# A change to a kernel

A Trainium2 kernel in Tile for eight cores. Each change is traced through the code before it is run; then its result is given, and at the end why.

## The inputs

From the reference program:

~~~python
kernel_name = 'mk_xattn_ffn_d1_seqx_r8_b32f87'
~~~

The reference program's inputs, by name, type and shape, before any split over the cores:

~~~text
x: bfloat16 [16, 128, 256]
ctx_2048: bfloat16 [16, 128, 256]
L0_xattn_time_decay: bfloat16 [256]
L0_xattn_time_first: bfloat16 [256]
L0_ffn_Wg: bfloat16 [16, 256]
L0_ffn_W1: bfloat16 [16, 176, 256]
L0_ffn_W3: bfloat16 [16, 176, 256]
L0_ffn_W2: bfloat16 [16, 256, 176]
L0_ffn_Ws1: bfloat16 [352, 256]
L0_ffn_Ws3: bfloat16 [352, 256]
L0_ffn_Ws2: bfloat16 [256, 352]
~~~

## The kernel

This version passes the check below.

~~~python
import concourse.bass as bass
import concourse.tile as tile
from concourse import mybir
from concourse.masks import make_identity
F32 = mybir.dt.float32
BF16 = mybir.dt.bfloat16
U32 = mybir.dt.uint32
ALU = mybir.AluOpType
ACT = mybir.ActivationFunctionType
AX = mybir.AxisListType
EIGHT = ("core_a", "core_b", "hbm")
GROUPS = [list(range(8))]
CLAMP = 2.0e17
def input_shard_spec():
    return {
        "x": (EIGHT, None, None),
        "ctx_2048": (EIGHT, None, None),
        "L0_ffn_W1": (EIGHT, None, None),
        "L0_ffn_W3": (EIGHT, None, None),
        "L0_ffn_W2": (EIGHT, None, None),
        "L0_ffn_Ws1": (EIGHT, None),
        "L0_ffn_Ws3": (EIGHT, None),
        "L0_ffn_Ws2": (None, EIGHT),
    }
def kernel(tc, ins, outs):
    nc = tc.nc
    with (
        tc.sbuf_pool(name="const", bufs=1) as const,
        tc.sbuf_pool(name="hp", bufs=3) as hp,
        tc.psum_pool(name="ph", bufs=2) as ph,
        tc.psum_pool(name="pm", bufs=2) as pm,
        tc.psum_pool(name="pacc", bufs=2) as pacc,
        tc.manual_schedule(),
    ):
        body(tc, nc, ins, outs[0], const, hp, ph, pm, pacc)
def body(tc, nc, ins, out, const, hp, ph, pm, pacc):
    V, S, G, T = nc.vector, nc.scalar, nc.gpsimd, nc.tensor
    x, ctx = ins["x"], ins["ctx_2048"]
    def sb(shape, dt, name):
        return const.tile(shape, dt, name=name)
    def sb2(shape, dt, name):
        return [const.tile(shape, dt, name=f"{name}{b}") for b in range(2)]
    xt = sb2([128, 256], BF16, "xt")
    ct = sb2([128, 256], BF16, "ct")
    wn = [sb([128, 3, 256], BF16, "w1n"), sb([128, 3, 256], BF16, "w3n")]
    wsn = [sb([44, 256], BF16, "ws1n"), sb([44, 256], BF16, "ws3n")]
    w2n = sb([128, 2, 396], BF16, "w2n")
    ws2 = sb([128, 2, 44], BF16, "ws2")
    tdf = sb([128, 2, 2], BF16, "tdf")
    wgn = sb([16, 256], BF16, "wgn")
    flat = [ins[n].rearrange("e i d -> (e i) d") for n in ("L0_ffn_W1", "L0_ffn_W3")]
    nc.sync.dma_start(out=xt[0][:], in_=x[0])
    for w in range(2):
        nc.scalar.dma_start(out=wn[w][:, 0:2, :], in_=flat[w][0:256].rearrange("(t p) d -> p t d", p=128))
    S.preload_act_table_set("natural_log_exp_and_others")
    with nc.allow_non_contiguous_dma("small vectors"):
        G.dma_start(out=tdf[:, 0, :], in_=ins["L0_xattn_time_decay"].rearrange("(h p) -> p h", p=128))
    nc.sync.dma_start(out=xt[1][:], in_=x[1])
    nc.sync.dma_start(out=ct[0][:], in_=ctx[0])
    for w in range(2):
        nc.sync.dma_start(out=wn[w][0:96, 2, :], in_=flat[w][256:352])
    nc.sync.dma_start(out=wsn[0][:], in_=ins["L0_ffn_Ws1"][:])
    nc.sync.dma_start(out=wsn[1][:], in_=ins["L0_ffn_Ws3"][:])
    nc.sync.dma_start(out=ct[1][:], in_=ctx[1])
    nc.sync.dma_start(out=w2n[:, :, 0:176], in_=ins["L0_ffn_W2"][0].rearrange("(k p) i -> p k i", p=128))
    nc.sync.dma_start(out=w2n[:, :, 192:368], in_=ins["L0_ffn_W2"][1].rearrange("(k p) i -> p k i", p=128))
    with nc.allow_non_contiguous_dma("small vectors"):
        nc.sync.dma_start(out=ws2[:], in_=ins["L0_ffn_Ws2"].rearrange("(k p) i -> p k i", p=128))
    nc.sync.dma_start(out=wgn[:], in_=ins["L0_ffn_Wg"][:])
    wl = [sb([128, 512], BF16, "wl0"), sb([128, 512], BF16, "wl1"), sb([128, 560], BF16, "wl2")]
    w2l = [sb([128, 512], BF16, "w2l0"), sb([128, 256], BF16, "w2l1")]
    d2l = sb([12, 256], BF16, "d2l")
    g13 = [sb([128, 8, 512], BF16, "g13a"), sb([128, 8, 512], BF16, "g13b"), sb([128, 8, 560], BF16, "g13c")]
    g2 = [sb([128, 8, 512], BF16, "g2a"), sb([128, 8, 256], BF16, "g2b")]
    gd = sb([96, 256], BF16, "gd")
    every = [sb([128, 8, 256], BF16, "every0"), sb([128, 8, 128], BF16, "every1"), sb([128, 8, 128], BF16, "every2")]
    pieces = [(g13[0], wl[0]), (g13[1], wl[1]), (g13[2], wl[2]), (g2[0], w2l[0]), (g2[1], w2l[1]), (gd, d2l)]
    epst = sb([128, 1], F32, "epst")
    G.memset(epst[:], 1e-5)
    idf = sb([128, 128], F32, "idf")
    make_identity(nc, idf[:])
    idb = sb([128, 128], BF16, "idb")
    G.tensor_copy(idb[:], idf[:])
    with nc.allow_non_contiguous_dma("small vectors"):
        G.dma_start(out=tdf[:, 1, :], in_=ins["L0_xattn_time_first"].rearrange("(h p) -> p h", p=128))
    with tc.collective(
        replica_groups=GROUPS, shared_outs=[p[0][:] for p in pieces] + [e[:] for e in every], sems=9
    ) as cc:
        rest(tc, nc, out, cc, locals())
def rest(tc, nc, out, cc, env):
    const, hp, ph, pm, pacc = (env[k] for k in ("const", "hp", "ph", "pm", "pacc"))
    V, S, G, T, sb, sb2 = (env[k] for k in ("V", "S", "G", "T", "sb", "sb2"))
    xt, ct, wn, wsn, w2n, ws2, tdf, wgn = (env[k] for k in ("xt", "ct", "wn", "wsn", "w2n", "ws2", "tdf", "wgn"))
    wl, w2l, d2l, g13, g2, gd, every, pieces = (env[k] for k in ("wl", "w2l", "d2l", "g13", "g2", "gd", "every", "pieces"))
    epst, idf, idb = (env[k] for k in ("epst", "idf", "idb"))
    neghalf = sb([128, 1], F32, "neghalf")
    G.memset(neghalf[:], -0.5)
    g8 = sb([128, 2, 8], F32, "g8")
    dl = sb2([128, 2, 128], F32, "dl")
    E = sb2([128, 2, 128], BF16, "E")
    A = sb2([128, 2, 128], F32, "A")
    B = sb2([128, 2, 128], F32, "B")
    for b in range(2):
        G.memset(dl[b][:, :, 0:1], 0.0)
        G.memset(E[b][:, :, 0:1], 1.0)
        G.memset(A[b][:, :, 0:1], 0.0)
        G.memset(B[b][:, :, 0:1], 0.0)
    G.memset(g8[:], -3.0e38)
    iota4 = sb([128, 16, 4], F32, "iota4")
    G.iota(iota4[:], pattern=[[1, 16], [0, 4]], base=0, channel_multiplier=0, allow_small_or_imprecise_dtypes=True)
    st = sb2([128, 6], F32, "st")
    mv = sb2([128, 2], F32, "mv")
    rs = sb2([128, 1], F32, "rs")
    kt = sb2([128, 256], F32, "kt")
    v = sb2([128, 2, 128], BF16, "v")
    wv = sb([128, 2], F32, "wv")
    nwv = sb([128, 2], F32, "nwv")
    uv = sb([128, 2], F32, "uv")
    kp = [None, None]
    vp = [None, None]
    wlv = [t[:, 0:512].rearrange("p (k w c) -> p k w c", k=2, w=2) for t in wl]
    wld = wl[2][:, 512:560].rearrange("p (k w c) -> p k w c", k=2, w=2)
    for b in range(2):
        V.bn_stats(st[b][:], xt[b][:])
        V.bn_aggr(mv[b][:], st[b][:])
        S.activation(rs[b][:], mv[b][:, 1:2], ACT.Ln, bias=epst[:])
        S.activation(rs[b][:], rs[b][:], ACT.Exp, scale=-0.5)
        V.tensor_scalar(kt[b][:], xt[b][:], mv[b][:, 0:1], rs[b][:], ALU.subtract, ALU.mult)
        if b == 0:
            S.activation(nwv[:], tdf[:, 0, :], ACT.Exp)
    V.tensor_scalar(wv[:], nwv[:], -1.0, None, ALU.mult)
    V.tensor_copy(uv[:], tdf[:, 1, :])
    def centre(b):
        kp[b] = pacc.tile([128, 2, 128], F32, name="kp", tag="acc")
        for h in range(2):
            T.transpose(kp[b][:, h, :], kt[b][:, h * 128 : (h + 1) * 128], idf[:])
    def vtrans(b):
        vp[b] = pm.tile([128, 2, 128], BF16, name="vp", tag="m")
        for h in range(2):
            T.transpose(vp[b][:, h, :], ct[b][:, h * 128 : (h + 1) * 128], idb[:])
    pwa = ph.tile([128, 2, 2, 256], BF16, name="pwa", tag="h1")
    pwb = ph.tile([128, 2, 2, 140], BF16, name="pwb", tag="h3")
    for t in range(2):
        for w in range(2):
            for k in range(2):
                T.transpose(pwa[:, k, w, t * 128 : (t + 1) * 128], wn[w][:, t, k * 128 : (k + 1) * 128], idb[:])
        if t == 0:
            centre(0)
    S.copy(wlv[0], pwa[:, :, :, 0:128])
    vtrans(0)
    centre(1)
    for w in range(2):
        for k in range(2):
            T.transpose(pwb[:, k, w, 0:96], wn[w][0:96, 2, k * 128 : (k + 1) * 128], idb[0:96, 0:96])
            T.transpose(pwb[:, k, w, 96:140], wsn[w][:, k * 128 : (k + 1) * 128], idb[0:44, 0:44])
    vtrans(1)
    wgt = sb([128, 2, 16], F32, "wgt")
    S.copy(v[0][:], vp[0][:])
    S.copy(wlv[1][:, :, :, 0:48], pwa[:, :, :, 128:176])
    S.copy(wlv[1][:, :, :, 64:128], pwa[:, :, :, 176:240])
    S.copy(wlv[1][:, :, :, 48:64], pwb[:, :, :, 96:112])
    sent = [0]
    def send(n):
        for _ in range(n):
            i = sent[0]
            sent[0] += 1
            dst, src = pieces[i]
            pat = "R p f -> S p R f" if i < 5 else "R p f -> S (R p) f"
            inc = cc.remote_dma_broadcast_einops(dst[:], src[:], remote_sem=cc.sems[i], repeat=pat)
            cc.wait_inc(cc.sems[i], inc, acquire=[dst[:]])
    send(1)
    P = sb2([128, 2, 128], F32, "P")
    X1 = sb2([128, 2, 128], BF16, "X1")
    X2 = sb2([128, 2, 128], BF16, "X2")
    e2v = sb2([128, 2, 128], BF16, "e2v")
    Ev = sb2([128, 2, 128], F32, "Ev")
    D = sb2([128, 2, 128], F32, "D")
    y = sb2([128, 2, 128], F32, "y")
    yp = [None, None]
    x1 = sb2([128, 256], F32, "x1")
    xn = sb2([128, 256], F32, "xn")
    xnt = sb2([128, 2, 128], BF16, "xnt")
    xnf = sb2([128, 2, 128], F32, "xnf")
    def wkv_max(b):
        for h in range(2):
            V.tensor_tensor_scan(P[b][:, h, :], wv[:, h : h + 1].to_broadcast([128, 128]), kp[b][:, h, :], -1.0e38, ALU.add, ALU.max)
        for h in range(2):
            V.tensor_tensor(dl[b][:, h, 1:], kp[b][:, h, 1:], P[b][:, h, :-1], ALU.subtract)
    def wkv_exp(b, which):
        for i in which:
            for h in range(2):
                if i == 0:
                    S.activation(X2[b][:, h, :], dl[b][:, h, :], ACT.Exp, bias=nwv[:, h : h + 1])
                elif i == 1:
                    S.activation(X1[b][:, h, :], dl[b][:, h, :], ACT.Exp, bias=wv[:, h : h + 1], scale=-1.0)
                else:
                    S.activation(E[b][:, h, 1:], dl[b][:, h, 1:], ACT.Exp, bias=uv[:, h : h + 1])
    def wkv_min(b):
        V.tensor_scalar(X2[b][:], X2[b][:], 1.0, None, ALU.min)
        V.tensor_tensor(e2v[b][:], X2[b][:], v[b][:], ALU.mult)
        V.tensor_scalar(X1[b][:], X1[b][:], 1.0, None, ALU.min)
    def wkv_scan(b, dst, add, halves=(0, 1)):
        for h in halves:
            V.tensor_tensor_scan(dst[b][:, h, 1:], X1[b][:, h, 0:127], add[b][:, h, 0:127], 0.0, ALU.mult, ALU.add)
    def wkv_den(b):
        V.tensor_scalar(E[b][:, :, 1:], E[b][:, :, 1:], CLAMP, None, ALU.min)
        V.tensor_tensor(D[b][:], B[b][:], E[b][:], ALU.add)
        G.tensor_tensor(Ev[b][:], E[b][:], v[b][:], ALU.mult)
        S.activation(D[b][:], D[b][:], ACT.Ln)
        S.activation(D[b][:], D[b][:], ACT.Exp, scale=-1.0)
    def wkv_y(b):
        for h in range(2):
            V.tensor_tensor(A[b][:, h], A[b][:, h], Ev[b][:, h], ALU.add)
        yp[b] = pm.tile([128, 256], F32, name="yp", tag="m")
        T.matmul(yp[b][:], idb[:], xt[b][:], start=True, stop=False)
        for h in range(2):
            V.tensor_tensor(y[b][:, h], A[b][:, h], D[b][:, h], ALU.mult)
            T.matmul(yp[b][:, h * 128 : (h + 1) * 128], y[b][:, h, :], idf[:], is_transpose=True, start=False, stop=(h == 1))
    st2 = sb2([128, 2, 6], F32, "st2")
    def ln2_stats(b):
        for h in range(2):
            V.bn_stats(st2[b][:, h], yp[b][:, h * 128 : (h + 1) * 128])
        V.bn_aggr(mv[b][:], st2[b][:])
        if b == 0:
            S.activation(rs[b][:], mv[b][:, 1:2], ACT.Ln, bias=epst[:])
            S.activation(rs[b][:], rs[b][:], ACT.Exp, scale=-0.5)
        else:
            G.tensor_scalar(rs[b][:], mv[b][:, 1:2], 1e-5, None, ALU.add)
            G.tensor_tensor(rs[b][:], rs[b][:], neghalf[:], ALU.pow)
    xp = [None, None]
    def ln2(b):
        xp[b] = pm.tile([128, 2, 128], F32, name="xp", tag="m")
        for h in range(2):
            c = slice(h * 128, (h + 1) * 128)
            V.tensor_scalar(xn[b][:, c], yp[b][:, c], mv[b][:, 0:1], rs[b][:], ALU.subtract, ALU.mult)
            T.transpose(xp[b][:, h, :], xn[b][:, c], idf[:])
    def ln2_out(b):
        V.tensor_copy(xnt[b][:, 0], xp[b][:, 0])
        if b == 0:
            V.tensor_copy(xnt[b][:, 1], xp[b][:, 1])
        else:
            S.copy(xnt[b][:, 1], xp[b][:, 1])
        S.copy(xnf[b][:], xp[b][:])
    def keep(b):
        S.copy(x1[b][:], yp[b][:])
    def fill(n):
        for _ in range(n):
            T.matmul(warm[:], idb[:], wl[0][:, 0:256], start=True, stop=True)
    G.tensor_copy(
        w2n[:, :, 0:384].rearrange("p k (g c) -> p k g c", c=192)[:, :, :, 176:192],
        ws2[:, :, 0:32].rearrange("p k (g c) -> p k g c", c=16),
    )
    G.tensor_copy(w2n[:, :, 384:396], ws2[:, :, 32:44])
    pw2 = ph.tile([128, 4, 256], BF16, name="pw2", tag="h1")
    for t in range(4):
        n = 128 if t < 3 else 12
        for k in range(2):
            T.transpose(pw2[0:n, t, k * 128 : (k + 1) * 128], w2n[:, k, t * 128 : t * 128 + n], idb[:])
    pg = ph.tile([128, 2, 16], BF16, name="pg", tag="h3")
    for k in range(2):
        T.transpose(pg[:, k, :], wgn[:, k * 128 : (k + 1) * 128], idb[0:16, 0:16])
    warm = pacc.tile([128, 256], F32, name="warm", tag="acc")
    wkv_max(0)
    wkv_exp(0, (0, 1, 2))
    wkv_max(1)
    send(1)
    fill(12)
    wkv_exp(1, (0, 1))
    wkv_min(0)
    wkv_scan(0, B, X2)
    wkv_den(0)
    wkv_scan(0, A, e2v)
    S.copy(v[1][:], vp[1][:])
    wkv_exp(1, (2,))
    wkv_y(0)
    fill(14)
    S.copy(wlv[2][:, :, :, 0:16], pwa[:, :, :, 240:256])
    S.copy(wlv[2][:, :, :, 16:112], pwb[:, :, :, 0:96])
    S.copy(wlv[2][:, :, :, 112:128], pwb[:, :, :, 112:128])
    S.copy(wld, pwb[:, :, :, 128:140])
    S.copy(w2l[0][:], pw2[:, 0:2, :].rearrange("p t c -> p (t c)"))
    wkv_min(1)
    wkv_scan(1, B, X2, (0,))
    ln2_stats(0)
    S.copy(w2l[1][:], pw2[:, 2, :])
    S.copy(d2l[:], pw2[0:12, 3, :])
    S.copy(wgt[:], pg[:])
    send(1)
    wkv_scan(1, B, X2, (1,))
    wkv_den(1)
    send(3)
    S.preload_act_table_set("silu_and_others")
    ln2(0)
    wkv_scan(1, A, e2v)
    ln2_out(0)
    CB = sb([128, 2, 16, 128], BF16, "CB")
    cdram = nc.dram_tensor("cdram", [32, 128], BF16)
    cT = sb([32, 128], BF16, "cT")
    def gate_logits():
        lp = pm.tile([128, 2, 16], F32, name="lp", tag="m")
        for b in range(2):
            for k in range(2):
                T.matmul(lp[:, b, :], xnf[b][:, k, :], wgt[:, k, :], start=(k == 0), stop=(k == 1))
        return lp
    def gate(lp):
        B16 = [128, 2, 16]
        mx = sb([128, 2], F32, "mx")
        V.tensor_reduce(mx[:], lp[:], AX.X, ALU.max)
        yield
        ls = sb(B16, F32, "ls")
        V.tensor_tensor(ls[:], lp[:], mx[:].unsqueeze(2).to_broadcast(B16), ALU.subtract)
        th = sb(B16, F32, "th")
        S.activation(th[:], ls[:], ACT.Tanh, scale=0.5)
        yield
        V.tensor_reduce(g8[:, :, 0:4], ls[:].rearrange("p b (g c) -> p b g c", c=4), AX.X, ALU.max)
        m8 = sb([128, 2, 8], F32, "m8")
        i8 = sb([128, 2, 8], U32, "i8")
        den = sb(B16, F32, "den")
        V.tensor_scalar(den[:], th[:], -1.0, 1.0, ALU.mult, ALU.add)
        yield
        for b in range(2):
            V.max(m8[:, b], g8[:, b])
        V.reciprocal(den[:], den[:])
        yield
        for b in range(2):
            V.max_index(i8[:, b], m8[:, b], g8[:, b])
        ex = sb(B16, F32, "ex")
        V.scalar_tensor_tensor(ex[:], th[:], 1.0, den[:], ALU.add, ALU.mult)
        yield
        fi = sb([128, 2, 8], F32, "fi")
        V.tensor_copy(fi[:], i8[:])
        sm = sb([128, 2], F32, "sm")
        V.tensor_reduce(sm[:], ex[:], AX.X, ALU.add)
        yield
        oh = sb([128, 2, 4, 2], F32, "oh")
        V.tensor_tensor(
            oh[:], iota4[:, 0:4, 0:2].unsqueeze(1).to_broadcast([128, 2, 4, 2]),
            fi[:, :, 0:2].unsqueeze(2).to_broadcast([128, 2, 4, 2]), ALU.is_equal)
        V.reciprocal(sm[:], sm[:])
        yield
        gm = sb([128, 2, 4], F32, "gm")
        V.tensor_reduce(gm[:], oh[:], AX.X, ALU.add)
        V.tensor_tensor(ex[:], ex[:], sm[:].unsqueeze(2).to_broadcast(B16), ALU.mult)
        yield
        V.tensor_scalar(gm[:], gm[:], 1.0, 1.0e30, ALU.subtract, ALU.mult)
        yield
        ml = sb(B16, F32, "ml")
        V.tensor_tensor(
            ml[:].rearrange("p b (g c) -> p b g c", c=4), ls[:].rearrange("p b (g c) -> p b g c", c=4),
            gm[:].unsqueeze(3).to_broadcast([128, 2, 4, 4]), ALU.add)
        yield
        m8b = sb([128, 2, 8], F32, "m8b")
        i8b = sb([128, 2, 8], U32, "i8b")
        for b in range(2):
            V.max(m8b[:, b], ml[:, b])
        yield
        for b in range(2):
            V.max_index(i8b[:, b], m8b[:, b], ml[:, b])
        yield
        fib = sb([128, 2, 8], F32, "fib")
        V.tensor_copy(fib[:], i8b[:])
        yield
        ohb = sb([128, 2, 16, 4], F32, "ohb")
        for b in range(2):
            V.tensor_tensor(ohb[:, b], iota4[:], fib[:, b, 0:4].unsqueeze(1).to_broadcast([128, 16, 4]), ALU.is_equal)
        yield
        sel = sb(B16, F32, "sel")
        V.tensor_reduce(sel[:], ohb[:], AX.X, ALU.add)
        yield
        V.tensor_tensor(cb[:], ex[:], sel[:], ALU.mult)
        yield
    cb = sb([128, 2, 16], BF16, "cb")
    def spread():
        cp = pm.tile([32, 128], BF16, name="cp", tag="m")
        T.transpose(cp[:], cb[:].rearrange("p b e -> p (b e)"), idb[:])
        S.copy(cT[:], cp[:])
        nc.sync.dma_start(out=cdram[:], in_=cT[:])
        for b in range(2):
            nc.sync.dma_start(
                out=CB[:, b].rearrange("p e t -> p (e t)"),
                in_=cdram[b * 16 : (b + 1) * 16].rearrange("e t -> (e t)").partition_broadcast(128),
            )
    gd13 = sb([128, 2, 2, 96], BF16, "gd13")
    H = sb2([128, 25, 128], BF16, "H")
    groups = [(j, q) for j in range(3) for q in range(2)] + [(3, 0)]
    pp = {}
    def mm1(b, gi):
        j, q = groups[gi]
        n, rows = (4, 128) if j < 3 else (1, 96)
        p1 = ph.tile([128, 4, 128], F32, name="p1", tag="h1")
        p3 = ph.tile([128, 4, 128], F32, name="p3", tag="h3")
        pp[b, gi] = p1, p3
        for w in range(2):
            for i in range(n):
                for k in range(2):
                    if j < 3:
                        lhs = g13[j][:, q * 4 + i, (k * 2 + w) * 128 : (k * 2 + w + 1) * 128]
                    else:
                        lhs = gd13[:, k, w, :]
                    T.matmul(pp[b, gi][w][0:rows, i, :], lhs, xnt[b][:, k, :], start=(k == 0), stop=(k == 1))
    def ew1(b, gi, via_act=False):
        j, q = groups[gi]
        n, rows = (4, 128) if j < 3 else (1, 96)
        p1, p3 = (p[0:rows, 0:n, :] for p in pp.pop((b, gi)))
        s = hp.tile([128, 4, 128], BF16, name="s")[0:rows, 0:n, :]
        S.activation(s, p1, ACT.Silu)
        if via_act:
            t = hp.tile([128, 4, 128], BF16, name="h3s")[0:rows, 0:n, :]
            S.copy(t, p3)
            p3 = t
        V.tensor_tensor(H[b][0:rows, gi * 4 : gi * 4 + n, :], s, p3, ALU.mult)
    def scale(b, gi, eng):
        j, q = groups[gi]
        rsl = slice(q * 4, q * 4 + 4)
        cv = CB[:, b].rearrange("p (r e) t -> p r e t", e=2)
        hh = H[b][:, gi * 4 : gi * 4 + 4, :] if j < 3 else None
        parts = {0: [(0, 128, 0)], 1: [(0, 48, 0), (64, 128, 1)], 2: [(0, 112, 1)], 3: []}[j]
        for lo, hi, e in parts:
            eng.tensor_tensor(hh[lo:hi], hh[lo:hi], cv[lo:hi, rsl, e, :], ALU.mult)
    acc = [None, None]
    def stage2(b, gi, d0=0, d1=256):
        j, q = groups[gi]
        n, rows = (4, 128) if j < 3 else (1, 96)
        if acc[b] is None:
            acc[b] = pacc.tile([128, 256], F32, name="acc", tag="acc")
        for i in range(n):
            r = q * 4 + i
            rhs = gd[:, d0:d1] if j == 3 else (
                g2[0][:, r, j * 256 + d0 : j * 256 + d1] if j < 2 else g2[1][:, r, d0:d1])
            T.matmul(acc[b][:, d0:d1], H[b][0:rows, gi * 4 + i, :], rhs, start=(gi == 0 and i == 0), stop=(j == 3))
    osb = sb2([128, 256], BF16, "osb")
    ov = out.rearrange("(r b) t d -> b t r d", b=2)
    def finish(i, b, d0, d1):
        V.tensor_tensor(osb[b][:, d0:d1], acc[b][:, d0:d1], x1[b][:, d0:d1], ALU.add)
        inc = cc.remote_dma_broadcast_einops(every[i][:], osb[b][:, d0:d1], remote_sem=cc.sems[6 + i], repeat="R p f -> S p R f")
        cc.wait_inc(cc.sems[6 + i], inc, acquire=[every[i][:]])
        nc.sync.dma_start(out=ov[b][:, :, d0:d1], in_=every[i][:])
    mm1(0, 0)
    wkv_y(1)
    mm1(0, 1)
    ln2_stats(1)
    ew1(0, 0)
    keep(0)
    mm1(0, 2)
    ew1(0, 1)
    ln2(1)
    ln2_out(1)
    mm1(0, 3)
    ew1(0, 2)
    lp = gate_logits()
    steps = gate(lp)
    G.tensor_copy(
        gd13[:].rearrange("p k w (r c) -> p (k w) r c", c=12),
        g13[2][:, :, 512:560].rearrange("p r (a c) -> p a r c", c=12),
    )
    next(steps)
    next(steps)
    todo = [(0, 4), (0, 5), (0, 6)] + [(1, gi) for gi in range(7)]
    prev = (0, 3)
    for i, (b, gi) in enumerate(todo):
        mm1(b, gi)
        ew1(*prev, via_act=i < 4)
        prev = (b, gi)
        for _ in range(4):
            next(steps, None)
        if i == 0:
            keep(1)
        if i == 5:
            spread()
    ew1(*prev)
    for gi in range(6):
        scale(0, gi, V)
    for gi in range(6):
        scale(1, gi, G if gi in (3, 5) else V)
    for gi in range(7):
        stage2(0, gi)
    finish(0, 0, 0, 256)
    for i, (d0, d1) in enumerate(((0, 128), (128, 256))):
        for gi in range(7):
            stage2(1, gi, d0, d1)
        finish(1 + i, 1, d0, d1)
~~~

## The check

Each version is built for the chip and then run in the instruction-level simulator with its race detector on. The run must end, and the outputs must be finite and agree with the reference within bounds. A version can fail by a data race, a semaphore race, a deadlock, NaN or inf, wrong values, a read of memory that it has not written, or a refusal by the build. The simulator fills memory that was never written with NaN and refuses most reads of bytes that still belong to an earlier tile. Tile gives a tile its slot at its first write; tiles of one tag take their slots in the order in which the code first writes them, while other ready work may be reordered; a deadlock over slots is found when the kernel is built.

## Change 1, to the kernel above

~~~diff
--- before.py
+++ after.py
@@ -294,92 +294,80 @@
     wkv_scan(1, A, e2v)
     ln2_out(0)
     CB = sb([128, 2, 16, 128], BF16, "CB")
-    cdram = nc.dram_tensor("cdram", [32, 128], BF16)
-    cT = sb([32, 128], BF16, "cT")
-    def gate_logits():
-        lp = pm.tile([128, 2, 16], F32, name="lp", tag="m")
-        for b in range(2):
-            for k in range(2):
-                T.matmul(lp[:, b, :], xnf[b][:, k, :], wgt[:, k, :], start=(k == 0), stop=(k == 1))
+    cdram = nc.dram_tensor("cdram", [2, 16, 128], BF16)
+    cT = sb2([16, 128], BF16, "cT")
+    cb = sb2([128, 16], BF16, "cb")
+    def logits(b):
+        lp = pm.tile([128, 16], F32, name="lp", tag="m")
+        for k in range(2):
+            T.matmul(lp[:], xnf[b][:, k, :], wgt[:, k, :], start=(k == 0), stop=(k == 1))
         return lp
-    def gate(lp):
-        B16 = [128, 2, 16]
-        mx = sb([128, 2], F32, "mx")
+    def gate(b, lp):
+        t = lambda shape, dt, name: const.tile(shape, dt, name=f"{name}{b}")
+        g4 = lambda ap: ap.rearrange("p (g c) -> p g c", c=4)
+        mx = t([128, 1], F32, "mx")
         V.tensor_reduce(mx[:], lp[:], AX.X, ALU.max)
         yield
-        ls = sb(B16, F32, "ls")
-        V.tensor_tensor(ls[:], lp[:], mx[:].unsqueeze(2).to_broadcast(B16), ALU.subtract)
-        th = sb(B16, F32, "th")
+        ls = t([128, 16], F32, "ls")
+        V.tensor_scalar(ls[:], lp[:], mx[:], None, ALU.subtract)
+        th = t([128, 16], F32, "th")
         S.activation(th[:], ls[:], ACT.Tanh, scale=0.5)
         yield
-        V.tensor_reduce(g8[:, :, 0:4], ls[:].rearrange("p b (g c) -> p b g c", c=4), AX.X, ALU.max)
-        m8 = sb([128, 2, 8], F32, "m8")
-        i8 = sb([128, 2, 8], U32, "i8")
-        den = sb(B16, F32, "den")
+        V.tensor_reduce(g8[:, b, 0:4], g4(ls[:]), AX.X, ALU.max)
+        yield
+        m8 = t([128, 8], F32, "m8")
+        V.max(m8[:], g8[:, b])
+        den = t([128, 16], F32, "den")
         V.tensor_scalar(den[:], th[:], -1.0, 1.0, ALU.mult, ALU.add)
         yield
-        for b in range(2):
-            V.max(m8[:, b], g8[:, b])
+        i8 = t([128, 8], U32, "i8")
+        V.max_index(i8[:], m8[:], g8[:, b])
         V.reciprocal(den[:], den[:])
         yield
-        for b in range(2):
-            V.max_index(i8[:, b], m8[:, b], g8[:, b])
-        ex = sb(B16, F32, "ex")
-        V.scalar_tensor_tensor(ex[:], th[:], 1.0, den[:], ALU.add, ALU.mult)
-        yield
-        fi = sb([128, 2, 8], F32, "fi")
+        fi = t([128, 8], F32, "fi")
         V.tensor_copy(fi[:], i8[:])
-        sm = sb([128, 2], F32, "sm")
-        V.tensor_reduce(sm[:], ex[:], AX.X, ALU.add)
-        yield
-        oh = sb([128, 2, 4, 2], F32, "oh")
-        V.tensor_tensor(
-            oh[:], iota4[:, 0:4, 0:2].unsqueeze(1).to_broadcast([128, 2, 4, 2]),
-            fi[:, :, 0:2].unsqueeze(2).to_broadcast([128, 2, 4, 2]), ALU.is_equal)
+        ex = t([128, 16], F32, "ex")
+        sm = t([128, 1], F32, "sm")
+        V.scalar_tensor_tensor(ex[:], th[:], 1.0, den[:], ALU.add, ALU.mult, accum_out=sm[:])
+        yield
+        oh = t([128, 4, 2], F32, "oh")
+        V.tensor_tensor(oh[:], iota4[:, 0:4, 0:2], fi[:, 0:2].unsqueeze(1).to_broadcast([128, 4, 2]), ALU.is_equal)
         V.reciprocal(sm[:], sm[:])
         yield
-        gm = sb([128, 2, 4], F32, "gm")
+        gm = t([128, 4], F32, "gm")
         V.tensor_reduce(gm[:], oh[:], AX.X, ALU.add)
-        V.tensor_tensor(ex[:], ex[:], sm[:].unsqueeze(2).to_broadcast(B16), ALU.mult)
         yield
         V.tensor_scalar(gm[:], gm[:], 1.0, 1.0e30, ALU.subtract, ALU.mult)
         yield
-        ml = sb(B16, F32, "ml")
-        V.tensor_tensor(
-            ml[:].rearrange("p b (g c) -> p b g c", c=4), ls[:].rearrange("p b (g c) -> p b g c", c=4),
-            gm[:].unsqueeze(3).to_broadcast([128, 2, 4, 4]), ALU.add)
-        yield
-        m8b = sb([128, 2, 8], F32, "m8b")
-        i8b = sb([128, 2, 8], U32, "i8b")
-        for b in range(2):
-            V.max(m8b[:, b], ml[:, b])
-        yield
-        for b in range(2):
-            V.max_index(i8b[:, b], m8b[:, b], ml[:, b])
-        yield
-        fib = sb([128, 2, 8], F32, "fib")
+        ml = t([128, 16], F32, "ml")
+        V.tensor_tensor(g4(ml[:]), g4(ls[:]), gm[:].unsqueeze(2).to_broadcast([128, 4, 4]), ALU.add)
+        yield
+        m8b = t([128, 8], F32, "m8b")
+        V.max(m8b[:], ml[:])
+        yield
+        i8b = t([128, 8], U32, "i8b")
+        V.max_index(i8b[:], m8b[:], ml[:])
+        yield
+        fib = t([128, 8], F32, "fib")
         V.tensor_copy(fib[:], i8b[:])
         yield
-        ohb = sb([128, 2, 16, 4], F32, "ohb")
-        for b in range(2):
-            V.tensor_tensor(ohb[:, b], iota4[:], fib[:, b, 0:4].unsqueeze(1).to_broadcast([128, 16, 4]), ALU.is_equal)
-        yield
-        sel = sb(B16, F32, "sel")
+        ohb = t([128, 16, 4], F32, "ohb")
+        V.tensor_tensor(ohb[:], iota4[:], fib[:, 0:4].unsqueeze(1).to_broadcast([128, 16, 4]), ALU.is_equal)
+        yield
+        sel = t([128, 16], F32, "sel")
         V.tensor_reduce(sel[:], ohb[:], AX.X, ALU.add)
         yield
-        V.tensor_tensor(cb[:], ex[:], sel[:], ALU.mult)
-        yield
-    cb = sb([128, 2, 16], BF16, "cb")
-    def spread():
-        cp = pm.tile([32, 128], BF16, name="cp", tag="m")
-        T.transpose(cp[:], cb[:].rearrange("p b e -> p (b e)"), idb[:])
-        S.copy(cT[:], cp[:])
-        nc.sync.dma_start(out=cdram[:], in_=cT[:])
-        for b in range(2):
-            nc.sync.dma_start(
-                out=CB[:, b].rearrange("p e t -> p (e t)"),
-                in_=cdram[b * 16 : (b + 1) * 16].rearrange("e t -> (e t)").partition_broadcast(128),
-            )
+        V.scalar_tensor_tensor(cb[b][:], ex[:], sm[:], sel[:], ALU.mult, ALU.mult)
+        yield
+    def spread(b):
+        cp = pm.tile([16, 128], BF16, name="cp", tag="m")
+        T.transpose(cp[:], cb[b][:], idb[:])
+        S.copy(cT[b][:], cp[:])
+        nc.sync.dma_start(out=cdram[b], in_=cT[b][:])
+        nc.sync.dma_start(
+            out=CB[:, b].rearrange("p e t -> p (e t)"),
+            in_=cdram[b].rearrange("e t -> (e t)").partition_broadcast(128),
+        )
     gd13 = sb([128, 2, 2, 96], BF16, "gd13")
     H = sb2([128, 25, 128], BF16, "H")
     groups = [(j, q) for j in range(3) for q in range(2)] + [(3, 0)]
@@ -398,7 +386,8 @@
                     else:
                         lhs = gd13[:, k, w, :]
                     T.matmul(pp[b, gi][w][0:rows, i, :], lhs, xnt[b][:, k, :], start=(k == 0), stop=(k == 1))
-    def ew1(b, gi, via_act=False):
+    ss = {}
+    def sil(b, gi, via_act=False):
         j, q = groups[gi]
         n, rows = (4, 128) if j < 3 else (1, 96)
         p1, p3 = (p[0:rows, 0:n, :] for p in pp.pop((b, gi)))
@@ -408,7 +397,11 @@
             t = hp.tile([128, 4, 128], BF16, name="h3s")[0:rows, 0:n, :]
             S.copy(t, p3)
             p3 = t
-        V.tensor_tensor(H[b][0:rows, gi * 4 : gi * 4 + n, :], s, p3, ALU.mult)
+        ss[b, gi] = s, p3
+    def h3(b, gi):
+        j, q = groups[gi]
+        n, rows = (4, 128) if j < 3 else (1, 96)
+        V.tensor_tensor(H[b][0:rows, gi * 4 : gi * 4 + n, :], *ss.pop((b, gi)), ALU.mult)
     def scale(b, gi, eng):
         j, q = groups[gi]
         rsl = slice(q * 4, q * 4 + 4)
@@ -436,45 +429,90 @@
         cc.wait_inc(cc.sems[6 + i], inc, acquire=[every[i][:]])
         nc.sync.dma_start(out=ov[b][:, :, d0:d1], in_=every[i][:])
     mm1(0, 0)
+    sil(0, 0)
     wkv_y(1)
+    g0 = gate(0, logits(0))
     mm1(0, 1)
     ln2_stats(1)
-    ew1(0, 0)
+    step = lambda g, n: [next(g, None) for _ in range(n)]
+    step(g0, 2)
+    h3(0, 0)
+    sil(0, 1)
+    mm1(0, 2)
     keep(0)
-    mm1(0, 2)
-    ew1(0, 1)
+    step(g0, 2)
+    sil(0, 2)
     ln2(1)
+    h3(0, 1)
     ln2_out(1)
     mm1(0, 3)
-    ew1(0, 2)
-    lp = gate_logits()
-    steps = gate(lp)
+    step(g0, 2)
+    h3(0, 2)
+    step(g0, 2)
+    g1 = gate(1, logits(1))
+    sil(0, 3, True)
+    mm1(0, 4)
+    step(g0, 2)
+    h3(0, 3)
+    step(g0, 3)
+    keep(1)
     G.tensor_copy(
         gd13[:].rearrange("p k w (r c) -> p (k w) r c", c=12),
         g13[2][:, :, 512:560].rearrange("p r (a c) -> p a r c", c=12),
     )
-    next(steps)
-    next(steps)
-    todo = [(0, 4), (0, 5), (0, 6)] + [(1, gi) for gi in range(7)]
-    prev = (0, 3)
-    for i, (b, gi) in enumerate(todo):
-        mm1(b, gi)
-        ew1(*prev, via_act=i < 4)
-        prev = (b, gi)
-        for _ in range(4):
-            next(steps, None)
-        if i == 0:
-            keep(1)
-        if i == 5:
-            spread()
-    ew1(*prev)
-    for gi in range(6):
-        scale(0, gi, V)
-    for gi in range(6):
-        scale(1, gi, G if gi in (3, 5) else V)
-    for gi in range(7):
+    sil(0, 4, True)
+    mm1(0, 5)
+    step(g0, 4)
+    h3(0, 4)
+    step(g1, 1)
+    sil(0, 5, True)
+    mm1(0, 6)
+    spread(0)
+    h3(0, 5)
+    step(g1, 3)
+    sil(0, 6)
+    mm1(1, 0)
+    h3(0, 6)
+    step(g1, 3)
+    sil(1, 0, True)
+    mm1(1, 1)
+    h3(1, 0)
+    step(g1, 4)
+    sil(1, 1, True)
+    mm1(1, 2)
+    h3(1, 1)
+    step(g1, 3)
+    sil(1, 2)
+    mm1(1, 3)
+    step(g1, 4)
+    h3(1, 2)
+    scale(0, 0, G)
+    scale(0, 2, G)
+    sil(1, 3, True)
+    mm1(1, 4)
+    spread(1)
+    h3(1, 3)
+    scale(0, 1, V)
+    scale(0, 3, V)
+    sil(1, 4)
+    stage2(0, 0)
+    stage2(0, 1)
+    mm1(1, 5)
+    h3(1, 4)
+    scale(0, 4, V)
+    scale(0, 5, V)
+    sil(1, 5)
+    stage2(0, 2)
+    stage2(0, 3)
+    mm1(1, 6)
+    h3(1, 5)
+    sil(1, 6)
+    h3(1, 6)
+    for gi in range(4, 7):
         stage2(0, gi)
     finish(0, 0, 0, 256)
+    for gi in range(6):
+        scale(1, gi, G if gi == 5 else V)
     for i, (d0, d1) in enumerate(((0, 128), (128, 256))):
         for gi in range(7):
             stage2(1, gi, d0, d1)
~~~

### Trace

1. The hunks, in order.
 - Gate hunk: `cdram` becomes [2,16,128]. `cT` and `cb` become pairs. `gate_logits()` with one `lp` [128,2,16] becomes `logits(b)` with `lp` [128,16] in pool `pm`, tag "m", once per batch. `gate(b, lp)` and `spread(b)` become per batch, so tag "m" gets two `lp` and two `cp`.
 - `ew1` splits into `sil` (ACT, tiles `s` and `h3s`, PSUM tags h1/h3) and `h3` (Vector, writes `H`).
 - Order hunk: `wkv_y(1)`, `logits(0)`, `keep(0)`, `ln2(1)`, `logits(1)`, `keep(1)`, both spreads, the scales and part of `stage2(0, …)` are interleaved anew. `gd13`'s copy moves.

2. Gate arithmetic and operands. `V.tensor_scalar(ls[:], lp[:], mx[:], None, ALU.subtract)` has one PSUM tensor and a [128,1] SBUF scalar, which is legal by the PSUM rule of at most one PSUM tensor input. `scalar_tensor_tensor(ex, th, 1.0, den, add, mult, accum_out=sm)` gives (1+tanh)/(1-tanh) and its row sum in fp32. `cb = ex*sm*sel`, with `sm` already inverted by `V.reciprocal(sm[:], sm[:])`, equals the old product. `oh` is [128,4,2] against `fi[:, 0:2].unsqueeze(1)`, the same comparison per batch. `g8[:, b, 4:8]` stays at -3.0e38 from the memset. The values close.

3. Yield counts. One `gate` has 16 yields: mx, th, g8, den, i8, ex, oh, gm, gm, ml, m8b, i8b, fib, ohb, sel, cb. Before `spread(0)`, `step(g0, …)` totals 2+2+2+2+2+3+4 = 17. Before `spread(1)`, `step(g1, …)` totals 1+3+3+4+3+4 = 18. Both generators have written `cb[b]` before the transpose reads it. Closed.

4. Names and sizes. `mx0`, `ls0`, `cT0`, `cb0` and the like are new and distinct (`ct0` differs from `cT0`). SBUF growth is a few hundred bytes a partition at most, so no sum is needed.

5. Tags h1/h3, two slots each. Without `via_act`, the p3 bank lives until `h3`. mm1(0,0) and mm1(0,1) fill both; `h3(0, 0)` and `sil(0, 0)` precede `mm1(0, 2)`. Middle: `sil(0, 5, True)` empties (0,5), `mm1(0, 6)` has a slot; `sil(0, 6)`, then `mm1(1, 0)` beside the live (0,6); `h3(0, 6)` precedes `mm1(1, 1)`. Late: (1,4) is live in h3 while `mm1(1, 5)` writes; `h3(1, 4)` precedes `mm1(1, 6)`. Never three live. `hp` tag `s` has three slots and at most two live. Closed.

6. Tag "m", two slots. Does each tile find a slot in written order?
 - `vp0`, `vp1` take both. `S.copy(v[0][:], vp[0][:])` frees the first for `yp0`; `S.copy(v[1][:], vp[1][:])` frees the second for `xp0`.
 - `ln2_out(0)` makes the last reads of `xp0`, so `yp1` in `wkv_y(1)` takes that slot.
 - `yp0` remains live: its last reader is `S.copy(x1[b][:], yp[b][:])` in `keep(0)`.
 - Next write: `g0 = gate(0, logits(0))`. The call `logits(0)` is evaluated at once and its matmul is the first write of `lp0`. The live tiles then are `yp0` (until `keep(0)`) and `yp1` (until `ln2_stats(1)`, `ln2(1)`, `keep(1)`). `lp0` is a third tile on two slots.

7. Can `keep(0)` run before `lp0`? In the written order the ACT line after `sil(0, 0)` is: the Tanh of `step(g0, 2)`, `sil(0, 1)`, then `keep(0)`. The Tanh reads `ls`, which reads `lp0`. `sil(0, 1)` reads p1 of `mm1(0, 1)`, which stands behind `logits(0)` on TensorE. The Trainium skill states that ACT is strict FIFO and that TensorE's matmuls keep program order. So `lp0` waits for `keep(0)`, and `keep(0)` waits behind work that needs `lp0`.

8. Could the other slot open instead? `yp1` is last read by `keep(1)`, far later, after `logits(1)`. It needs `ln2_stats(1)`, which Vector can do, and `ln2(1)`, whose `xp1` is a further tile of tag "m" and must follow `lp0`. No help there.

9. Could the scheduler lift `keep(0)`? Its inputs are ready early, and a reordering scheduler could issue it while `lp0` waits, after which the chain opens. The kernel, however, runs inside `tc.manual_schedule()`, whose definition is not printed. Its name, and the hand-placed `fill(12)` and `fill(14)` lines, suggest that the written order is kept. Before the change `keep(0)` precedes `ln2(1)`, whose `xp1` needed exactly that slot, and `gate_logits()` came after both, so the written order never needed three tiles. The doubt remains, and it is the main chance of a pass.

10. Rest of tag "m", assuming `lp0` is placed: `xp1` beside `yp1` needs `lp0` released, and `step(g0, 2)` reads it twice before `ln2(1)`. `lp1` takes `xp1`'s slot after `ln2_out(1)`. `cp0` and `cp1` follow `keep(1)`. These close.

11. Remaining moves. `gd13`'s copy precedes `mm1(0, 6)`, its first reader. `scale(0, 0, G)` and `scale(0, 2, G)` touch only SBUF, legal for GpSimd, and follow `spread(0)`'s fill of `CB[:, 0]` and the `h3` writes. `stage2(0, 0)` to `stage2(0, 3)` follow the scales of the same `gi`. `acc[0]` sits in its own bank with one `start`, so interleaved mm1 groups in h1/h3 banks do not clear its bits. `acc[0]` takes a slot left by `kp`, `acc[1]` the other. `finish` keeps `cc.sems[6 + i]` unique. `cdram[b]` halves are disjoint, each read after its write by Tile's tracking. No fault there.

12. Weighing: one fault is found, the slot cycle over tag "m" at `logits(0)`: three live tiles on two slots, with the release `keep(0)` written after two ACT instructions that depend on the blocked tile. If the written order holds, it is certain and the build would meet it. It is escaped only if `keep(0)` may be issued ahead. The forecast is a deadlock over slots, found at build.

Verdict before the run: it deadlocks (chance of passing: 27 in 100).

### Result

The version deadlocked.

~~~text
concourse.bass_interp.DeadlockException: Deadlock detected!
Tile lp_441 (needed by I-442, InstMatmult from kernel.py::303) is waiting for a slot of tag 'm' of pool 'pm' (bufs=2); all of that tag's slots are held by yp_341, yp_435.
If the tiles on a line above must be live at the same time, raise bufs= for their tag or give some of them another tag.
Core 0, ins I-443, InstMatmult from kernel.py::303 deadlocked waiting for instruction I-442, InstMatmult from kernel.py::303 to start in instruction I-443
Core 0, ins I-446, InstMatmult from kernel.py::388 deadlocked waiting for instruction I-443, InstMatmult from kernel.py::303 to start in instruction I-446
Core 0, ins I-447, InstMatmult from kernel.py::388 deadlocked waiting for instruction I-446, InstMatmult from kernel.py::388 to start in instruction I-447
Core 0, ins I-448, InstMatmult from kernel.py::388 deadlocked waiting for instruction I-447, InstMatmult from kernel.py::388 to start in instruction I-448
Core 0, ins I-451, InstMatmult from kernel.py::388 deadlocked waiting for instruction I-450, InstMatmult from kernels/tile_own_1
~~~

## Trying a fix

Steps 6 and 7 found this fault: lp_441 is lp0 from logits(0), and yp_341 and yp_435 are yp0 and yp1 holding the two slots of tag 'm'. The repair must write keep(0), the last reader of yp0, before lp0.

~~~diff
--- before.py
+++ after.py
@@ -431,4 +431,5 @@
     mm1(0, 0)
     sil(0, 0)
+    keep(0)
     wkv_y(1)
     g0 = gate(0, logits(0))
@@ -440,5 +441,4 @@
     sil(0, 1)
     mm1(0, 2)
-    keep(0)
     step(g0, 2)
     sil(0, 2)
~~~

Behind sil(0, 0), keep(0) needs nothing from lp0, so yp0's slot opens. Then lp0 sits beside yp1, the first two gate steps release it for xp1, ln2_out(1) frees that slot for lp1, and keep(1) precedes cp0: never three live. No tile or byte is added. The remaining risk is what the deadlock hid: the sum by accum_out and the new interleaving of the h1 and h3 banks, which recounts clean. Chance of passing: 85 in 100.

The patched version passed the check.

The run confirms that `keep(0)` written ahead of `wkv_y(1)` opens the slot and that the check finds no second fault behind it; the patched version was not run on a chip. It cures the fault by moving the last reader of `yp0`, with the change's interleaving otherwise kept. It gives up only the later place of that copy on ScalarE. The sentence that the repair must write `keep(0)` before `lp0` is stricter than the rule: any place between `sil(0, 0)` and the Tanh of `step(g0, 2)`, even after `logits(0)`, gives ScalarE the same order and would do by the rule. Only the printed place was run.

## Why change 1 failed

The rule comes from the text of the check and its message: a tile needs a free slot at its first write, and tiles of one tag are first written in code order. Under `tc.manual_schedule()`, the release that the waiting tile needs must therefore not stand, on its own engine's queue, behind work that needs that tile. Before the change, `keep(0)` was written ahead of `gate_logits()`, which protected these lines.

On a chip. The build stops while the instructions are being ordered, so no program exists and nothing reaches a chip.

The trace in hindsight. The forecast was right: steps 6 and 7 found the cycle that the run met. The doubt in step 9 rested on the unprinted definition of `tc.manual_schedule()`; the result settles that `keep(0)` was not lifted ahead. Recounted, step 3's 16 yields, 17 steps of `g0` and 18 of `g1` hold. The operand legality in step 2, the tags in step 5, the rest of tag "m" in step 10 and the moves in step 11 are borne out by the patched version, which changes only the place of `keep(0)`.

To carry over. When a change under `tc.manual_schedule()` moves a tile's first write earlier, or a release later, list the live tiles of its tag, and check that each release needed is written ahead of every instruction, on its own engine's queue, that depends on the waiting tile, directly or through another engine's queue, as `sil(0, 1)` does through TensorE's.
